# Regrouping the LSTM gate PSUM banks (gi / fo) and moving the output-gate and cell arithmetic in the per-step schedule of both layers

A Trainium2 kernel in raw Bass, reviewed for correctness before it was run.

## The reference

~~~python
import numpy as np
import jax
import jax.numpy as jnp
def _softmax(x, axis=-1):
    return jax.nn.softmax(x, axis=axis)
def _gelu(x):
    return jax.nn.gelu(x, approximate=True)
def _silu(x):
    return jax.nn.silu(x)
def _sigmoid(x):
    return jax.nn.sigmoid(x)
def _layernorm(x, axis=-1, eps=1e-05):
    m = jnp.mean(x, axis=axis, keepdims=True)
    v = jnp.var(x, axis=axis, keepdims=True)
    return (x - m) / jnp.sqrt(v + eps)
def _scatter_add(tgt, idx, src, axis=0):
    return tgt.at[idx].add(src)
def _segment_sum(src, seg, n):
    return jax.ops.segment_sum(src, seg, n)
kernel_name = 'mk_adaln_attn_ffn_d1_seqx_r8_466056'
def setup_inputs(seed: int=0):
    np.random.seed(seed)
    _w = jnp.asarray
    def _rec_inputs():
        import jax
        import jax.numpy as jnp
        _rk = jax.random.key(seed)
        x = -0.0003929 + 0.9999 * jax.random.normal(jax.random.fold_in(_rk, 1), (16, 128, 128), jnp.float32)
        _lenS = 128 - jax.random.randint(jax.random.fold_in(_rk, 7), (16,), 0, max(1, 128 // 4) + 1, jnp.int32)
        _lenS2 = 128 - jax.random.randint(jax.random.fold_in(_rk, 8), (16,), 0, max(1, 128 // 4) + 1, jnp.int32)
        cond_1024 = 0.00513981 + 1.0024 * jax.random.normal(jax.random.fold_in(_rk, 11), (16, 128), jnp.float32)
        return (x, cond_1024)
    x, cond_1024 = _rec_inputs()
    def _L0_cond_setup():
        import jax, jax.numpy as jnp
        import numpy as np
        D = 128
        H = 128
        key = jax.random.key(seed)
        k1, k2, k3, k4 = jax.random.split(key, 4)
        x = jax.random.normal(k1, (32, 64, D), dtype=jnp.float32)
        h0 = jax.random.normal(k2, (32, H), dtype=jnp.float32)
        Wx = jax.random.normal(k3, (D, 4 * H), dtype=jnp.float32) / jnp.sqrt(float(D))
        Wh = jax.random.normal(k4, (H, 4 * H), dtype=jnp.float32) / jnp.sqrt(float(H))
        b = jnp.zeros((4 * H,), dtype=jnp.float32)
        return {'x': x, 'h0': h0, 'Wx': Wx, 'Wh': Wh, 'b': b}
    _L0_cond_all = _L0_cond_setup()
    _L0_cond_in = {k: v for k, v in _L0_cond_all.items() if k in ('Wx', 'Wh', 'b')}
    del _L0_cond_all
    def _L0_attn_setup():
        import jax, jax.numpy as jnp
        import numpy as np
        import math
        IN_DIM = 128
        LATENT_DIM = 32
        OUT_DIM = 128
        def _kaiming(key, fan_out, fan_in):
            std = math.sqrt(2.0 / fan_in)
            return jax.random.normal(key, (fan_out, fan_in), dtype=jnp.float32) * std
        key = jax.random.key(seed)
        kx, kt, kp, kg = jax.random.split(key, 4)
        x = jax.random.normal(kx, (8, 512, IN_DIM), dtype=jnp.float32)
        W_theta = _kaiming(kt, LATENT_DIM, IN_DIM)
        W_phi = _kaiming(kp, LATENT_DIM, IN_DIM)
        W_g = _kaiming(kg, OUT_DIM, IN_DIM)
        return {'x': x, 'W_theta': W_theta, 'W_phi': W_phi, 'W_g': W_g}
    _L0_attn_all = _L0_attn_setup()
    _L0_attn_in = {k: v for k, v in _L0_attn_all.items() if k in ('W_theta', 'W_phi', 'W_g')}
    del _L0_attn_all
    def _L0_cond2_setup():
        import jax, jax.numpy as jnp
        import numpy as np
        import math
        N, T, D, H = (64, 64, 128, 128)
        key = jax.random.key(seed)
        k1, k2, k3, k4 = jax.random.split(key, 4)
        x = jax.random.normal(k1, (N, T, D), dtype=jnp.float32)
        h0 = jax.random.normal(k2, (N, H), dtype=jnp.float32)
        Wx = jax.random.normal(k3, (D, 4 * H), dtype=jnp.float32) / math.sqrt(D)
        Wh = jax.random.normal(k4, (H, 4 * H), dtype=jnp.float32) / math.sqrt(H)
        b = jnp.zeros((4 * H,), dtype=jnp.float32)
        return {'x': x, 'h0': h0, 'Wx': Wx, 'Wh': Wh, 'b': b}
    _L0_cond2_all = _L0_cond2_setup()
    _L0_cond2_in = {k: v for k, v in _L0_cond2_all.items() if k in ('Wx', 'Wh', 'b')}
    del _L0_cond2_all
    def _L0_ffn_setup():
        import jax, jax.numpy as jnp
        import numpy as np
        HIDDEN = 128
        INTER = 512
        key = jax.random.key(seed)
        k1, k2, k3, k4, k5 = jax.random.split(key, 5)
        hidden_states = jax.random.normal(k1, (4, 256, HIDDEN), dtype=jnp.float32)
        W1 = jax.random.normal(k2, (HIDDEN, INTER), dtype=jnp.float32) * (1.0 / np.sqrt(HIDDEN))
        b1 = jax.random.normal(k3, (INTER,), dtype=jnp.float32) * 0.02
        W2 = jax.random.normal(k4, (INTER, HIDDEN), dtype=jnp.float32) * (1.0 / np.sqrt(INTER))
        b2 = jax.random.normal(k5, (HIDDEN,), dtype=jnp.float32) * 0.02
        return {'hidden_states': hidden_states, 'W1': W1, 'b1': b1, 'W2': W2, 'b2': b2}
    _L0_ffn_all = _L0_ffn_setup()
    _L0_ffn_in = {k: v for k, v in _L0_ffn_all.items() if k in ('W1', 'b1', 'W2', 'b2')}
    del _L0_ffn_all
    return {'x': x, 'cond_1024': cond_1024, 'L0_cond_Wx': _L0_cond_in['Wx'], 'L0_cond_Wh': _L0_cond_in['Wh'], 'L0_cond_b': _L0_cond_in['b'], 'L0_attn_W_theta': _L0_attn_in['W_theta'], 'L0_attn_W_phi': _L0_attn_in['W_phi'], 'L0_attn_W_g': _L0_attn_in['W_g'], 'L0_cond2_Wx': _L0_cond2_in['Wx'], 'L0_cond2_Wh': _L0_cond2_in['Wh'], 'L0_cond2_b': _L0_cond2_in['b'], 'L0_ffn_W1': _L0_ffn_in['W1'], 'L0_ffn_b1': _L0_ffn_in['b1'], 'L0_ffn_W2': _L0_ffn_in['W2'], 'L0_ffn_b2': _L0_ffn_in['b2']}
def reference(x, cond_1024, L0_cond_Wx, L0_cond_Wh, L0_cond_b, L0_attn_W_theta, L0_attn_W_phi, L0_attn_W_g, L0_cond2_Wx, L0_cond2_Wh, L0_cond2_b, L0_ffn_W1, L0_ffn_b1, L0_ffn_W2, L0_ffn_b2):
    import jax
    import jax.numpy as jnp
    def _L0_cond_ref(x, h0, Wx, Wh, b):
        import jax, jax.numpy as jnp
        import numpy as np
        D = 128
        H = 128
        Hdim = h0.shape[1]
        x_proj = jnp.einsum('ntd,df->ntf', x, Wx) + b
        def step(carry, xp_t):
            prev_h, prev_c = carry
            h_bar = xp_t + prev_h @ Wh
            i = jax.nn.sigmoid(h_bar[:, 0:Hdim])
            f = jax.nn.sigmoid(h_bar[:, Hdim:2 * Hdim])
            o = jax.nn.sigmoid(h_bar[:, 2 * Hdim:3 * Hdim])
            g = jnp.tanh(h_bar[:, 3 * Hdim:4 * Hdim])
            next_c = f * prev_c + i * g
            next_h = o * jnp.tanh(next_c)
            return ((next_h, next_c), next_h)
        c0 = jnp.zeros_like(h0)
        xs = jnp.swapaxes(x_proj, 0, 1)
        _, hs = jax.lax.scan(step, (h0, c0), xs)
        return jnp.swapaxes(hs, 0, 1)
    def _L0_attn_ref(x, W_theta, W_phi, W_g):
        import jax, jax.numpy as jnp
        import numpy as np
        import math
        IN_DIM = 128
        LATENT_DIM = 32
        OUT_DIM = 128
        def _kaiming(key, fan_out, fan_in):
            std = math.sqrt(2.0 / fan_in)
            return jax.random.normal(key, (fan_out, fan_in), dtype=jnp.float32) * std
        theta_x = jnp.einsum('bnf,lf->bnl', x, W_theta)
        phi_x = jnp.einsum('bnf,lf->bnl', x, W_phi)
        fun_g_x = jnp.einsum('bnf,of->bno', x, W_g)
        scale = 1.0 / math.sqrt(IN_DIM)
        att = jnp.einsum('bnl,bml->bnm', theta_x, phi_x) * scale
        return jnp.einsum('bnm,bmo->bno', att, fun_g_x)
    def _L0_cond2_ref(x, h0, Wx, Wh, b):
        import jax, jax.numpy as jnp
        import numpy as np
        import math
        N, T, D, H = (64, 64, 128, 128)
        Hdim = h0.shape[1]
        c0 = jnp.zeros_like(h0)
        xW = jnp.einsum('ntd,dk->tnk', x, Wx) + b
        def step(carry, xw_t):
            prev_h, prev_c = carry
            a = xw_t + prev_h @ Wh
            i = jax.nn.sigmoid(a[:, :Hdim])
            f = jax.nn.sigmoid(a[:, Hdim:2 * Hdim])
            o = jax.nn.sigmoid(a[:, 2 * Hdim:3 * Hdim])
            g = jnp.tanh(a[:, 3 * Hdim:])
            next_c = f * prev_c + i * g
            next_h = o * jnp.tanh(next_c)
            return ((next_h, next_c), next_h)
        _, hs = jax.lax.scan(step, (h0, c0), xW)
        return jnp.transpose(hs, (1, 0, 2))
    def _L0_ffn_ref(hidden_states, W1, b1, W2, b2):
        import jax, jax.numpy as jnp
        import numpy as np
        HIDDEN = 128
        INTER = 512
        h = jax.nn.relu(jnp.einsum('bsh,hi->bsi', hidden_states, W1) + b1)
        return jnp.einsum('bsi,ih->bsh', h, W2) + b2
    x = x + _L0_attn_ref(_L0_cond_ref(x, cond_1024, L0_cond_Wx, L0_cond_Wh, L0_cond_b), L0_attn_W_theta, L0_attn_W_phi, L0_attn_W_g)
    x = x + _L0_ffn_ref(_L0_cond2_ref(x, cond_1024, L0_cond2_Wx, L0_cond2_Wh, L0_cond2_b), L0_ffn_W1, L0_ffn_b1, L0_ffn_W2, L0_ffn_b2)
    return x
_drawn_inputs = setup_inputs
def setup_inputs(seed=0):
    import zlib
    import numpy as np
    out = dict(_drawn_inputs(seed))
    spreads = {'L0_cond_b': (0.0, 0.1), 'L0_cond2_b': (0.0, 0.294)}
    factors = {'L0_ffn_b1': 4.233, 'L0_ffn_b2': 2.885}
    for name, (base, spread) in spreads.items():
        noise = np.random.default_rng([zlib.crc32(name.encode()), seed]).standard_normal(out[name].shape)
        drawn = base * np.exp(spread * noise) if base else spread * noise
        out[name] = jnp.asarray(drawn.astype(out[name].dtype))
    for name, factor in factors.items():
        out[name] = (out[name] * factor).astype(out[name].dtype)
    return out
~~~

## The kernel before

This version failed with a data race:

~~~text
PsumBankConflict: PSUM bank conflict (core 0): Activation READ(fig0) and the earlier PE WRITE(fig0) both use PSUM bank 0, partitions 0-31, and nothing orders them: the earlier instruction is PE instruction #51 and engine Activation is only synchronized with PE instructions through #45. Two engines may not access one 2048-byte PSUM bank within the same 32-partition quadrant at the same time, reads included and whether or not their bytes overlap (here partitions 0-127 on PE and 0-127 on Activation): the bank is one single-ported RAM per partition and the hardware does not arbitrate. On trn2 the NEFF runs to completion and NRT reports TRAINIUM_NC_ERROR_TYPE_PSUM_COLLISION (NRT_EXEC_COMPLETED_WITH_ERR, code 1004), a colliding read can return corrupted data and a colliding Activation or DVE write is mostly dropped; measured for every pairing of a PE write, an Activation read or write and a DVE read or write in one block, clean across quadrants and across banks. Order the two with a semaphore wait, or put them on different banks. (neuron-cc's scheduler fences such pairs, in a pass concourse does not run; Tile serializes the accesses to each PSUM bank.)
Prior Instruction I-302 :  PE Matmult out=[dt.float32@fig0_set+16:[[512, 128], [1, 16]]] in=[dt.float16@h_lo_set+240:[[256, 128], [1, 16]], dt.bfloat16@wh_parts1_set+1024:[[1536, 128], [1, 128]]] start_tensor_calc=False stop_tensor_calc=True tile_size=(128, 128) tile_position=(0, 0)  update:S[gi_ready1]++1
[cut]
~~~

~~~python
import math
from contextlib import ExitStack
import concourse.bass as bass
from concourse import mybir
def build(nc, x, cond, l1_wx, l1_wh, l1_b, w_theta, w_phi, w_g,
          l2_wx, l2_wh, l2_b, f_w1, f_b1, f_w2, f_b2, out):
    f32 = mybir.dt.float32
    bf16 = mybir.dt.bfloat16
    f16 = mybir.dt.float16
    ALU = mybir.AluOpType
    ACT = mybir.ActivationFunctionType
    NB, T, D = x.shape
    H = D
    LAT = w_theta.shape[0]
    P = 128
    CH = P // NB
    NCH = T // CH
    ITER = NCH // 2
    STEPS = 2 * CH
    NJ = f_w1.shape[1] // P
    WARM1 = [1, 1, 0, 2, 2, 2, 2, 2]
    WARM2 = [0, 0, 0, 0, 0, 0, 2, 3]
    GI, GF, GO, GG = range(4)
    FIG = [GG, GI, GG, GF]
    HS = 2.0 ** 14
    H_UNIT = 2.0 * HS
    SC_OUT = 1.0 / math.sqrt(D)
    ctx = ExitStack()
    with ctx:
        def sb(name, shape, dt=f32):
            return ctx.enter_context(nc.sbuf_tensor(name, shape, dt))
        def ps(name):
            return ctx.enter_context(nc.psum_tensor(name, [P, 512], f32))
        def sem(name):
            return ctx.enter_context(nc.semaphore(name))
        x_rows = sb("x_rows", [P, 2, D])
        xT = sb("xT", [P, NCH + 1, P])
        x2T = sb("x2T", [P, NCH + 1, P])
        xin = sb("xin", [P, 2, P])
        xres = sb("xres", [P, 2, P])
        ident = sb("ident", [P, P])
        ones = sb("ones", [P, P])
        wx = [sb(f"wx{n}", [P, 4 * H]) for n in (1, 2)]
        wh = [sb(f"wh{n}", [P, 4 * H]) for n in (1, 2)]
        bias = [sb(f"bias{n}", [P, 4 * H]) for n in (1, 2)]
        cond_rows = sb("cond_rows", [NB, H])
        h0 = sb("h0", [P, NB])
        wh_parts = [sb(f"wh_parts{n}", [P, 3, 4 * H], bf16) for n in (1, 2)]
        wh_rest = [sb(f"wh_rest{n}", [P, 4 * H]) for n in (1, 2)]
        wtp = sb("wtp", [P, 2, D])
        wg_rows = sb("wg_rows", [P, D])
        proj = sb("proj", [P, 2, D])
        w1 = sb("w1", [P, NJ * P])
        w2 = sb("w2", [P, NJ, D])
        b1 = sb("b1", [P, NJ])
        b2 = sb("b2", [P, D])
        scan_in = sb("scan_in", [P, NB, 6])
        ftanh = sb("ftanh", [P, NB])
        c_half = sb("c_half", [P, NB])
        ogate = sb("ogate", [P, NB])
        ogate1 = sb("ogate1", [P, NB])
        h_hi = sb("h_hi", [P, STEPS, NB], f16)
        h_lo = sb("h_lo", [P, STEPS, NB], f16)
        warm = sb("warm", [P, 1])
        warm_w = sb("warm_w", [P, P], bf16)
        warm_x = sb("warm_x", [P, 512], bf16)
        ring = sb("ring", [P, STEPS, NB])
        hist = sb("hist", [P, NCH, P])
        rows = sb("rows", [P, 2, 2 * D])
        rows_t = sb("rows_t", [P, NB, 2 * D])
        pb = sb("pb", [P, NB, D])
        relu = sb("relu", [P, NJ, P])
        y_sb = sb("y_sb", [P, 2, D])
        fig = [ps("fig0"), ps("fig1")]
        ob = [ps("ob0"), ps("ob1")]
        cell = ps("cell")
        bankU, bankV, bankY = ps("bankU"), ps("bankV"), ps("bankY")
        c_scan = cell[:, 0:3 * NB]
        c_psum = c_scan.rearrange("p (b k) -> p b k", k=3)[:, :, 2]
        tanhc = cell[:, 4 * NB:5 * NB]
        s_id = sem("s_id")
        s_w2l = sem("s_w2l")
        s_x0 = sem("s_x0")
        rows_loaded = [sem("rows_loaded0"), sem("rows_loaded1")]
        x_tr = sem("x_tr")
        x_cp = sem("x_cp")
        cond_tr = sem("cond_tr")
        wtp_cleared = sem("wtp_cleared")
        bias1_cleared = sem("bias1_cleared")
        s_attn_w = sem("s_attn_w")
        proj_mm = sem("proj_mm")
        s_const = sem("s_const")
        wx_ready = sem("wx_ready")
        wh_ready = sem("wh_ready")
        bias_ready = sem("bias_ready")
        s_wx1 = sem("s_wx1")
        s_wh1 = sem("s_wh1")
        s_b1 = sem("s_b1")
        s_setA = sem("s_setA")
        s_setB = sem("s_setB")
        h0_done = sem("h0_done")
        bankY_read = sem("bankY_read")
        f_ready = [sem("f_ready1"), sem("f_ready2")]
        gi_ready = [sem("gi_ready1"), sem("gi_ready2")]
        o_ready = [sem("o_ready1"), sem("o_ready2")]
        f_done = [sem("f_done1"), sem("f_done2")]
        gi_done = [sem("gi_done1"), sem("gi_done2")]
        tanh_done = [sem("tanh_done1"), sem("tanh_done2")]
        kept_done = [sem("kept_done1"), sem("kept_done2")]
        c_ready = [sem("c_ready1"), sem("c_ready2")]
        h_ready = [sem("h_ready1"), sem("h_ready2")]
        hi_ready = [sem("hi_ready1"), sem("hi_ready2")]
        lo_ready = [sem("lo_ready1"), sem("lo_ready2")]
        s_part = [sem("s_part1"), sem("s_part2")]
        hist_done = sem("hist_done")
        rows_ready = sem("rows_ready")
        rows_moved = [sem("rows_moved0"), sem("rows_moved1")]
        outer_ready = sem("outer_ready")
        pb_kept = sem("pb_kept")
        attn_ready = sem("attn_ready")
        x2_first = sem("x2_first")
        x2_done = sem("x2_done")
        xin_loaded = [sem("xin_loaded0"), sem("xin_loaded1")]
        xres_loaded = [sem("xres_loaded0"), sem("xres_loaded1")]
        xp_done = sem("xp_done")
        u_ready = sem("u_ready")
        relu_done = sem("relu_done")
        y_ready = sem("y_ready")
        y_copied = sem("y_copied")
        y_stored = [sem("y_stored0"), sem("y_stored1")]
        block = ctx.enter_context(nc.Block())
        def gate_cols(g):
            return slice(g * H, (g + 1) * H)
        x_ctb = x.rearrange("b (c t) d -> c t b d", t=CH)
        out_tb = out.rearrange("b (c t) d -> c t b d", t=CH)
        def split_wh(eng, e, layer):
            done, w, parts, rest = s_part[layer], wh[layer], wh_parts[layer], wh_rest[layer]
            e.tensor_scalar(parts[:, 0, :], w[:], 1.0 / H_UNIT, None, ALU.mult).then_inc(done, 1)
            eng.wait_ge(done, 1)
            if layer == 0:
                e.scalar_tensor_tensor(out=rest[:], in0=w[:], scalar=1.0 / H_UNIT, in1=parts[:, 0, :],
                                       op0=ALU.mult, op1=ALU.subtract).then_inc(done, 1)
            else:
                e.tensor_scalar(rest[:], w[:], 1.0 / H_UNIT, None, ALU.mult).then_inc(done, 1)
                eng.wait_ge(done, 2)
                e.tensor_tensor(out=rest[:], in0=rest[:], in1=parts[:, 0, :], op=ALU.subtract).then_inc(done, 1)
            eng.wait_ge(done, 2 + layer)
            e.tensor_copy(parts[:, 1, :], rest[:]).then_inc(done, 1)
            eng.wait_ge(done, 3 + layer)
            e.tensor_tensor(out=parts[:, 2, :], in0=rest[:], in1=parts[:, 1, :], op=ALU.subtract).then_inc(done, 1)
        def start_h(layer):
            nc.vector.memset(h_hi[:, STEPS - 1, :], 0.0).then_inc(hi_ready[layer], 1)
            nc.vector.memset(h_lo[:, STEPS - 1, :], 0.0).then_inc(lo_ready[layer], 1)
            nc.vector.memset(c_half[:], 0.0)
        @block.sync
        def _(sp):
            sp.dma_start(x_rows[:, 0, :], x_ctb[0]).then_inc(rows_loaded[0], 16)
            sp.dma_start(cond_rows[:], cond).then_inc(s_x0, 16)
            sp.dma_start(x_rows[:, 1, :], x_ctb[1]).then_inc(rows_loaded[1], 16)
            sp.sem_inc(rows_moved[0], 32)
            sp.sem_inc(rows_moved[1], 16)
            def move_rows(c, slot):
                sp.wait_ge(bankY_read, c + 3)
                sp.dma_start(rows_t[c * CH:(c + 1) * CH, :, :], rows[:, slot, :]).then_inc(rows_moved[slot], 16)
            for c in range(NCH):
                if c < NCH - 1:
                    sp.wait_ge(x_tr, c + 1)
                    sp.dma_start(x_rows[:, c % 2, :], x_ctb[min(c + 2, NCH - 1)]).then_inc(rows_loaded[c % 2], 16)
                if c >= 1:
                    move_rows(c - 1, c % 2)
            move_rows(NCH - 1, 0)
            sp.wait_ge(x2_done, NB // 4)
            sp.wait_ge(s_setB, 1)
            sp.dma_start(xres[:, 1, :], x2T[:, NCH, :]).then_inc(xres_loaded[1], 16)
            sp.sem_inc(y_stored[0], 16)
            sp.sem_inc(y_stored[1], 32)
            def bring(i, half):
                c = i * 2 + half
                if not (isinstance(c, int) and c == 0):
                    sp.wait_ge(y_ready, c)
                sp.dma_start(xres[:, half:half + 1, :], x2T[:, bass.ds(c, 1), :]).then_inc(xres_loaded[half], 16)
                if not (isinstance(c, int) and c == 0):
                    sp.wait_ge(xp_done, c)
                sp.dma_start(xin[:, 1 - half:2 - half, :], x2T[:, bass.ds(c + 1, 1), :]).then_inc(xin_loaded[1 - half], 16)
            def store(c, slot, count):
                sp.wait_ge(y_copied, count + 1)
                sp.dma_start(out_tb[c], y_sb[:, slot, :]).then_inc(y_stored[slot], 16)
            bring(0, 0)
            bring(0, 1)
            store(0, 0, 2)
            with sp.Fori(1, ITER) as i:
                bring(i, 0)
                c1 = sp.snap(i * 2 - 1)
                sp.wait_ge(y_copied, c1 + 3)
                sp.dma_start(out_tb[bass.ds(c1, 1)].rearrange("o t b d -> (o t) b d"), y_sb[:, 1, :]).then_inc(y_stored[1], 16)
                bring(i, 1)
                c2 = sp.snap(i * 2)
                sp.wait_ge(y_copied, c2 + 3)
                sp.dma_start(out_tb[bass.ds(c2, 1)].rearrange("o t b d -> (o t) b d"), y_sb[:, 0, :]).then_inc(y_stored[0], 16)
            store(NCH - 1, 1, NCH + 1)
            for slot in range(2):
                sp.wait_ge(y_stored[slot], 16 * (NCH // 2 + 1 + slot))
        SETB = 1 + 3 + 1
        @block.gpsimd
        def _(pool):
            nc.gpsimd.memset(ident[:], 0.0).then_inc(s_id, 1)
            pool.wait_ge(s_id, 1)
            nc.gpsimd.affine_select(out=ident[:], in_=ident[:], compare_op=ALU.not_equal, fill=1.0, base=0,
                                    pattern=[[-1, P]], channel_multiplier=1).then_inc(s_id, 1)
            nc.gpsimd.memset(wtp[:], 0.0).then_inc(wtp_cleared, 1)
            pool.wait_ge(wtp_cleared, 1)
            pool.dma_start(wtp[0:LAT, 0, :], w_theta).then_inc(s_attn_w, 16)
            pool.dma_start(wtp[0:LAT, 1, :], w_phi).then_inc(s_attn_w, 16)
            pool.dma_start(wg_rows[:], w_g).then_inc(s_attn_w, 16)
            nc.gpsimd.memset(bias[1][:], 0.0).then_inc(s_setA, 1)
            pool.wait_ge(s_setA, 1)
            pool.dma_start(bias[1][0:1, :], l2_b.unsqueeze(0)).then_inc(s_w2l, 16)
            pool.dma_start(wx[1][:], l2_wx).then_inc(s_w2l, 16)
            pool.dma_start(wh[1][:], l2_wh).then_inc(s_w2l, 16)
            pool.dma_start(w1[:], f_w1).then_inc(s_w2l, 16)
            pool.dma_start(w2[:], f_w2.rearrange("(j p) d -> p j d", p=P)).then_inc(s_w2l, 16)
            pool.dma_start(b1[:], f_b1.rearrange("(j p) -> p j", p=P), allow_slow_non_contiguous=True).then_inc(s_w2l, 16)
            pool.dma_start(b2[:], f_b2.unsqueeze(0).broadcast_to([P, D])).then_inc(s_w2l, 16)
            nc.gpsimd.memset(x2T[:, NCH, :], 0.0).then_inc(s_setB, 1)
            pool.wait_ge(s_w2l, 112)
            for w in (wx[1], wh[1], bias[1]):
                nc.gpsimd.tensor_scalar(w[:, gate_cols(GG)], w[:, gate_cols(GG)], 2.0, None, ALU.mult).then_inc(s_setB, 1)
            nc.gpsimd.tensor_scalar(w1[:], w1[:], 1.0 / H_UNIT, None, ALU.mult).then_inc(s_setB, 1)
            pool.wait_ge(s_setB, SETB)
            split_wh(pool, nc.gpsimd, 1)
        OUTER_BANKS = [bankU, cell, bankV, bankY]
        @block.tensor
        def _(pe):
            BLOCKS = range(5)
            def gate_of(k):
                return (FIG + [GO])[k]
            def gate_out(p, k):
                if k == 4:
                    return ob[p][:, 0:P]
                return fig[p][:, :].rearrange("p (t k b) -> p t k b", k=4, b=NB)[:, :, k, :]
            def moving(tile, k):
                return tile if k == 4 else tile.rearrange("p (t b) -> p t b", b=NB)
            def bias_gate(layer, p, k):
                return nc.tensor.matmul(gate_out(p, k), bias[layer][:, gate_cols(gate_of(k))], moving(ones[:, :], k),
                                        start=k in (0, 4), stop=False, skip_group_check=True)
            def project_gate(layer, p, k, tile):
                return nc.tensor.matmul(gate_out(p, k), wx[layer][:, gate_cols(gate_of(k))], moving(tile, k),
                                        start=False, stop=False, skip_group_check=True)
            def keep_warm(bank, n):
                for _ in range(n):
                    nc.tensor.matmul(bank[:, :], warm_w[:], warm_x[:], start=True, stop=True)
            def initial(layer):
                for k in BLOCKS:
                    dst = ob[0][:, 0:NB] if k == 4 else fig[0][:, k * NB:k * NB + NB]
                    nc.tensor.matmul(dst, wh[layer][:, gate_cols(gate_of(k))], h0[:], start=False, stop=True,
                                     skip_group_check=True)
            def step(layer, s, count):
                p, t = s // CH, s % CH
                def passes(h, gs):
                    for g in gs:
                        h_s = h[:, (s - 1) % STEPS, :]
                        if g == GO:
                            dst = ob[p][:, NB * t:NB * t + NB]
                        elif g == GG:
                            dst = fig[p][:, 4 * NB * t:4 * NB * (t + 1)].rearrange("p (k b) -> p k b", k=4)[:, 0:3:2, :]
                            h_s = h_s.unsqueeze(1).broadcast_to([P, 2, NB])
                        else:
                            c0 = (4 * t + FIG.index(g)) * NB
                            dst = fig[p][:, c0:c0 + NB]
                        for part in range(3):
                            last = nc.tensor.matmul(dst, wh_parts[layer][:, part, gate_cols(g)], h_s,
                                                    start=False, stop=True, skip_group_check=True)
                    return last
                pe.wait_ge(hi_ready[layer], count)
                passes(h_hi, [GF, GG, GI])
                pe.wait_ge(lo_ready[layer], count)
                passes(h_lo, [GF]).then_inc(f_ready[layer], 1)
                passes(h_lo, [GG, GI]).then_inc(gi_ready[layer], 1)
                passes(h_hi, [GO])
                passes(h_lo, [GO]).then_inc(o_ready[layer], 1)
            pe.wait_ge(s_id, 2)
            pe.wait_ge(rows_loaded[0], 16)
            nc.tensor.transpose(bankU[:, 0:P], x_rows[:, 0, :], ident[:]).then_inc(x_tr, 1)
            pe.wait_ge(s_x0, 16)
            nc.tensor.transpose(bankY[:, 0:NB], cond_rows[:], ident[0:NB, 0:NB]).then_inc(cond_tr, 1)
            pe.wait_ge(s_const, 2)
            keep_warm(bankV, 14)
            pe.wait_ge(bias_ready, 1)
            for k in BLOCKS:
                bias_gate(0, 0, k)
            pe.wait_ge(h0_done, 1)
            pe.wait_ge(wh_ready, 1)
            initial(0)
            pe.wait_ge(x_cp, 1)
            pe.wait_ge(wx_ready, 1)
            for k in BLOCKS:
                project_gate(0, 0, k, xT[:, 0, :])
            pe.wait_ge(s_attn_w, 48)
            nc.tensor.matmul(bankY[:, 0:P], wtp[:, 1, :], wtp[:, 0, :], start=True, stop=True)
            nc.tensor.transpose(bankY[:, P:2 * P], wg_rows[:], ident[:]).then_inc(proj_mm, 1)
            pe.wait_ge(s_part[0], 4)
            def row_products(half):
                nc.tensor.matmul(bankY[:, 0:2 * D], ring[:, CH * half:CH * half + CH, :].rearrange("p t b -> p (t b)"),
                                 proj[:].rearrange("p a n -> p (a n)"), start=True, stop=True).then_inc(rows_ready, 1)
            with pe.Fori(0, ITER) as i:
                for s in range(STEPS):
                    p, t = s // CH, s % CH
                    step(0, s, i * STEPS + (s + 1))
                    if t == 0:
                        pe.wait_ge(rows_loaded[1 - p], i * 16 + 16 * (p + 1))
                        nc.tensor.transpose(bankU[:, 0:P], x_rows[:, 1 - p, :], ident[:]).then_inc(x_tr, 1)
                        pe.wait_ge(bankY_read, i * 2 + (p + 1))
                        row_products(1 - p)
                    if t in (1, 2):
                        for k in ((0, 1), (2, 3, 4))[t - 1]:
                            bias_gate(0, 1 - p, k)
                    if t == 3:
                        pe.wait_ge(x_cp, i * 2 + (p + 2))
                    if t >= 3:
                        rhs = xT[:, bass.ds(i * 2 + (p + 1), 1), :].rearrange("p c n -> p (c n)")
                        project_gate(0, 1 - p, t - 3, rhs)
                    keep_warm(bankV, WARM1[t])
            pe.wait_ge(h_ready[0], T)
            pe.wait_ge(bankY_read, NCH + 1)
            row_products(1)
            pe.wait_ge(s_setB, SETB)
            for k in BLOCKS:
                bias_gate(1, 0, k)
            initial(1)
            keep_warm(bankV, 4)
            pe.wait_ge(bankY_read, NCH + 2)
            pe.wait_ge(hist_done, NCH)
            pe.wait_ge(rows_moved[1], 16 * (ITER + 1))
            pe.wait_ge(rows_moved[0], 16 * (ITER + 2))
            def outer_pair(q):
                if q >= len(OUTER_BANKS):
                    pe.wait_ge(pb_kept, q - len(OUTER_BANKS) + 1)
                for k in range(2):
                    last = nc.tensor.matmul(OUTER_BANKS[q % len(OUTER_BANKS)][:, P * k:P * k + P],
                                            rows_t[:, 2 * q + k, 0:D], rows_t[:, 2 * q + k, D:2 * D],
                                            start=True, stop=True)
                last.then_inc(outer_ready, 1)
            hist_b = hist[:].rearrange("p c (t b) -> p b (c t)", b=NB)
            def attend_pair(q):
                pe.wait_ge(pb_kept, q + 1)
                if q >= 4 and q % 2 == 0:
                    pe.wait_ge(x2_done, q // 2 - 1)
                for k in range(2):
                    c0 = P * (2 * (q % 2) + k)
                    last = nc.tensor.matmul((fig[1], ob[1])[q // 2 % 2][:, c0:c0 + P], pb[:, 2 * q + k, :],
                                            hist_b[:, 2 * q + k, :], start=True, stop=True)
                last.then_inc(attn_ready, 1)
            PAIRS = NB // 2
            for q in range(PAIRS + 2):
                if q < PAIRS:
                    outer_pair(q)
                if q >= 2:
                    attend_pair(q - 2)
            pe.wait_ge(x2_first, NB // 4)
            for k in BLOCKS:
                last = project_gate(1, 0, k, x2T[:, 0, :])
            last.then_inc(xp_done, 1)
            pe.wait_ge(s_part[1], 5)
            def ffn_up(half, j):
                return nc.tensor.matmul(bankU[:, P * j:P * j + P],
                                        w1[:, j * P:j * P + P],
                                        ring[:, CH * half:CH * half + CH, :].rearrange("p t b -> p (t b)"),
                                        start=True, stop=True)
            def ffn_down(j):
                return nc.tensor.matmul(bankY[:, 0:D], relu[:, j, :], w2[:, j, :], start=False, stop=(j == NJ - 1))
            def residual(half):
                return nc.tensor.matmul(bankY[:, 0:D], xres[:, half, :], ident[:], start=True, stop=False)
            with pe.Fori(0, ITER) as i:
                for s in range(STEPS):
                    p, t = s // CH, s % CH
                    step(1, s, i * STEPS + (s + 1))
                    c = i * 2 + p
                    if t == 0:
                        for j in range(2):
                            ffn_up(1 - p, j)
                    if t == 1:
                        for j in range(2, 4):
                            last = ffn_up(1 - p, j)
                        last.then_inc(u_ready, 1)
                    if t == 2:
                        pe.wait_ge(xres_loaded[1 - p], i * 16 + 16)
                        pe.wait_ge(y_copied, c + 1)
                        residual(1 - p)
                    if t == 4:
                        pe.wait_ge(relu_done, c * 4 + 2)
                        ffn_down(0)
                        ffn_down(1)
                    if t == 5:
                        pe.wait_ge(relu_done, c * 4 + 4)
                        ffn_down(2)
                        ffn_down(3).then_inc(y_ready, 1)
                    for k in {0: [0], 1: [1], 2: [2, 3], 3: [4]}.get(t, []):
                        bias_gate(1, 1 - p, k)
                    if t == 3:
                        pe.wait_ge(xin_loaded[1 - p], i * 16 + 16)
                    for k in {3: [0, 1], 4: [2], 5: [3], 6: [4]}.get(t, []):
                        last = project_gate(1, 1 - p, k, xin[:, 1 - p, :])
                    if t == 6:
                        last.then_inc(xp_done, 1)
                    keep_warm(bankV, WARM2[t])
            pe.wait_ge(xres_loaded[1], 16 * (ITER + 1))
            pe.wait_ge(y_copied, NCH + 1)
            residual(1)
            pe.wait_ge(h_ready[1], T)
            for j in range(4):
                last = ffn_up(1, j)
            last.then_inc(u_ready, 1)
            for j in range(4):
                pe.wait_ge(relu_done, 4 * NCH + 1 + j)
                last = ffn_down(j)
            last.then_inc(y_ready, 1)
        @block.scalar
        def _(act):
            act.dma_start(wh[0][:], l1_wh).then_inc(s_wh1, 16)
            act.dma_start(wx[0][:], l1_wx).then_inc(s_wx1, 16)
            act.wait_ge(bias1_cleared, 1)
            act.dma_start(bias[0][0:1, :], l1_b.unsqueeze(0)).then_inc(s_b1, 16)
            act.wait_ge(s_id, 2)
            nc.scalar.activation(warm[:], ident[:, 0:1], ACT.Tanh)
            act.wait_ge(x_tr, 1)
            nc.scalar.copy(xT[:, 0, :], bankU[:, 0:P]).then_inc(x_cp, 1)
            act.wait_ge(cond_tr, 1)
            nc.scalar.copy(h0[:], bankY[:, 0:NB]).then_inc(h0_done, 1)
            act.wait_ge(proj_mm, 1)
            nc.scalar.mul(proj[:, 0, :], bankY[:, 0:P], SC_OUT / H_UNIT ** 2)
            nc.scalar.mul(proj[:, 1, :], bankY[:, P:2 * P], 1.0 / H_UNIT).then_inc(bankY_read, 1)
            def step(layer, s, n):
                p, t = s // CH, s % CH
                n1 = n + 1
                block = fig[p][:, 4 * NB * t:4 * NB * (t + 1)].rearrange("p (k b) -> p k b", b=NB)
                act.wait_ge(f_ready[layer], n1)
                nc.scalar.activation(ftanh[:], block[:, 3, :], ACT.Tanh, scale=0.5).then_inc(f_done[layer], 1)
                act.wait_ge(gi_ready[layer], n1)
                nc.scalar.activation(scan_in[:, :, 1:4].rearrange("p b k -> p k b"), block[:, 0:3, :], ACT.Tanh,
                                     scale=0.5).then_inc(gi_done[layer], 1)
                act.wait_ge(o_ready[layer], n1)
                nc.scalar.activation(ogate[:], ob[p][:, NB * t:NB * t + NB], ACT.Tanh,
                                     scale=0.5).then_inc(tanh_done[layer], 1)
                act.wait_ge(tanh_done[layer], n * 3 + 1)
                nc.scalar.activation(ogate1[:], ogate[:], ACT.Identity, bias=HS, scale=HS).then_inc(tanh_done[layer], 1)
                act.wait_ge(c_ready[layer], n1)
                nc.scalar.activation(tanhc, c_psum, ACT.Tanh,
                                     scale=0.5).then_inc(tanh_done[layer], 1)
            def keep_rows(slot, i, c):
                act.wait_ge(rows_moved[slot], i * 16 + 16)
                act.wait_ge(rows_ready, c + 1)
                nc.scalar.copy(rows[:, slot, :], bankY[:, 0:2 * D]).then_inc(bankY_read, 1)
            with act.Fori(0, ITER) as i:
                for s in range(STEPS):
                    step(0, s, i * STEPS + s)
                    p, t = s // CH, s % CH
                    if t == 1:
                        c = act.snap(i * 2 + (p + 1))
                        act.wait_ge(x_tr, i * 2 + (p + 2))
                        nc.scalar.copy(xT[:, bass.ds(c, 1), :].rearrange("p c n -> p (c n)"),
                                       bankU[:, 0:P]).then_inc(x_cp, 1)
                    if t == 2:
                        keep_rows(p, i, i * 2 + p)
            keep_rows(0, ITER, NCH)
            for q in range(NB // 2):
                act.wait_ge(outer_ready, q + 1)
                nc.scalar.copy(pb[:, 2 * q:2 * q + 2, :].rearrange("p a n -> p (a n)"),
                               OUTER_BANKS[q % len(OUTER_BANKS)][:, 0:2 * D]).then_inc(pb_kept, 1)
            with act.Fori(0, ITER) as i:
                for s in range(STEPS):
                    step(1, s, i * STEPS + s)
        @block.vector
        def _(dve):
            nc.vector.memset(bias[0][:], 0.0).then_inc(bias1_cleared, 1)
            nc.vector.memset(ones[:], 1.0).then_inc(s_const, 1)
            nc.vector.memset(warm_w[:], 1.0)
            nc.vector.memset(warm_x[:], 1.0).then_inc(s_const, 1)
            nc.vector.memset(ring[:, CH:STEPS, :], 0.0)
            nc.vector.memset(scan_in[:, :, 0], 0.0)
            nc.vector.memset(scan_in[:, :, 4], 1.0)
            start_h(0)
            dve.wait_ge(s_wh1, 16)
            nc.vector.tensor_scalar(wh[0][:, gate_cols(GG)], wh[0][:, gate_cols(GG)], 2.0, None,
                                    ALU.mult).then_inc(wh_ready, 1)
            dve.wait_ge(s_b1, 16)
            nc.vector.tensor_scalar(bias[0][:, gate_cols(GG)], bias[0][:, gate_cols(GG)], 2.0, None,
                                    ALU.mult).then_inc(bias_ready, 1)
            dve.wait_ge(s_wx1, 16)
            nc.vector.tensor_scalar(wx[0][:, gate_cols(GG)], wx[0][:, gate_cols(GG)], 2.0, None,
                                    ALU.mult).then_inc(wx_ready, 1)
            dve.wait_ge(wh_ready, 1)
            split_wh(dve, nc.vector, 0)
            def step(layer, s, n):
                n1 = n + 1
                dve.wait_ge(f_done[layer], n1)
                nc.vector.scalar_tensor_tensor(out=scan_in[:, :, 5], in0=ftanh[:], scalar=1.0, in1=c_half[:],
                                               op0=ALU.add, op1=ALU.mult).then_inc(kept_done[layer], 1)
                dve.wait_ge(gi_done[layer], n1)
                dve.wait_ge(kept_done[layer], n1)
                pairs = scan_in[:].rearrange("p b k -> p (b k)")
                nc.vector.tensor_tensor_scan(c_scan, pairs[:, 0:6 * NB:2], pairs[:, 1:6 * NB:2], 0.0,
                                             ALU.mult, ALU.add).then_inc(c_ready[layer], 1)
                dve.wait_ge(c_ready[layer], n1)
                nc.vector.tensor_scalar(c_half[:], c_psum, 0.5, None, ALU.mult)
                dve.wait_ge(tanh_done[layer], n * 3 + 3)
                nc.vector.tensor_tensor(out=h_hi[:, s, :], in0=ogate1[:], in1=tanhc,
                                        op=ALU.mult).then_inc(hi_ready[layer], 1)
                nc.vector.tensor_tensor(out=ring[:, s, :], in0=ogate1[:], in1=tanhc,
                                        op=ALU.mult).then_inc(h_ready[layer], 1)
                dve.wait_ge(h_ready[layer], n1)
                nc.vector.tensor_tensor(out=h_lo[:, s, :], in0=ring[:, s, :], in1=h_hi[:, s, :],
                                        op=ALU.subtract).then_inc(lo_ready[layer], 1)
            with dve.Fori(0, ITER) as i:
                for s in range(STEPS):
                    step(0, s, i * STEPS + s)
                    p, t = s // CH, s % CH
                    if t == CH - 1:
                        c = dve.snap(i * 2 + p)
                        nc.vector.tensor_copy(hist[:, bass.ds(c, 1), :].rearrange("p c n -> p (c n)"),
                                              ring[:, CH * p:CH * p + CH, :].rearrange("p t b -> p (t b)")
                                              ).then_inc(hist_done, 1)
            dve.wait_ge(lo_ready[0], T + 1)
            start_h(1)
            xb = xT[:, 0:NCH, :].rearrange("p c (t b) -> p b c t", b=NB)
            x2b = x2T[:, 0:NCH, :].rearrange("p c (t b) -> p b c t", b=NB)
            for q in range(NB // 4):
                dve.wait_ge(attn_ready, 2 * q + 2)
                o = (fig[1], ob[1])[q % 2][:, :].rearrange("p (b n) -> p b n", b=4)
                b4 = slice(4 * q, 4 * q + 4)
                nc.vector.tensor_tensor(out=x2b[:, b4, 0, :], in0=o[:, :, 0:CH], in1=xb[:, b4, 0, :],
                                        op=ALU.add).then_inc(x2_first, 1)
                nc.vector.tensor_tensor(out=x2b[:, b4, 1:NCH, :],
                                        in0=o[:, :, CH:T].rearrange("p b (c t) -> p b c t", t=CH),
                                        in1=xb[:, b4, 1:NCH, :], op=ALU.add).then_inc(x2_done, 1)
            dve.wait_ge(s_setB, SETB)
            dve.sem_inc(y_copied, 1)
            def relu_block(j):
                nc.vector.tensor_scalar(relu[:, j, :], bankU[:, P * j:P * j + P],
                                        b1[:, j:j + 1], 0.0, ALU.add, ALU.max).then_inc(relu_done, 1)
            with dve.Fori(0, ITER) as i:
                for s in range(STEPS):
                    p, t = s // CH, s % CH
                    step(1, s, i * STEPS + s)
                    c = i * 2 + p
                    if t == 2:
                        dve.wait_ge(u_ready, c + 1)
                        relu_block(0)
                        relu_block(1)
                    if t == 3:
                        relu_block(2)
                        relu_block(3)
                    if t == 6:
                        dve.wait_ge(y_stored[1 - p], i * 16 + 16)
                        dve.wait_ge(y_ready, c + 1)
                        nc.vector.tensor_tensor(out=y_sb[:, 1 - p, :], in0=bankY[:, 0:D], in1=b2[:],
                                                op=ALU.add).then_inc(y_copied, 1)
            for j in range(4):
                if j == 0:
                    dve.wait_ge(u_ready, NCH + 1)
                relu_block(j)
            dve.wait_ge(y_stored[1], 16 * ITER + 16)
            dve.wait_ge(y_ready, NCH + 1)
            nc.vector.tensor_tensor(out=y_sb[:, 1, :], in0=bankY[:, 0:D], in1=b2[:], op=ALU.add).then_inc(y_copied, 1)
_INS = ['x', 'cond_1024', 'L0_cond_Wx', 'L0_cond_Wh', 'L0_cond_b', 'L0_attn_W_theta', 'L0_attn_W_phi', 'L0_attn_W_g',
        'L0_cond2_Wx', 'L0_cond2_Wh', 'L0_cond2_b', 'L0_ffn_W1', 'L0_ffn_b1', 'L0_ffn_W2', 'L0_ffn_b2']
def kernel(**inputs):
    import numpy as _np
    import concourse.bacc as _bacc
    from concourse import mybir as _mybir
    from concourse.bass_utils import run_bass_kernel_spmd as _run
    nc = _bacc.Bacc("TRN2", target_bir_lowering=False, num_devices=1)
    arrays, args = {}, []
    for name in _INS:
        a = _np.ascontiguousarray(inputs[name])
        arrays[f"in_{name}_dram"] = a
        args.append(nc.dram_tensor(f"in_{name}_dram", a.shape, _mybir.dt.from_np(a.dtype), kind="ExternalInput").ap())
    x = inputs['x']
    out = nc.dram_tensor("out_0_dram", tuple(x.shape), _mybir.dt.float32, kind="ExternalOutput").ap()
    build(nc, *args, out)
    r = _run(nc, [arrays], core_ids=[0])
    return r.results[0]["out_0_dram"]
~~~

## The change

The four gates of each LSTM step are laid out in two pairs of PSUM banks. `gi` holds the doubled candidate gate and the input gate, and `fo` holds the forget and output gates, so ScalarE can read the forget gate while TensorE finishes the candidate and input gates in the other bank. TensorE returns to `fo` for the low-part output-gate pass only after the forget gate has been read. The output gate's scale and shift moves from ScalarE to VectorE, where it overlaps the tanh of the cell. The halved cell state is computed after that tanh, so the two engines take turns on the `cell` bank.

~~~diff
--- before.py
+++ after.py
@@ -20,9 +20,9 @@
     NJ = f_w1.shape[1] // P
     WARM1 = [1, 1, 0, 2, 2, 2, 2, 2]
     WARM2 = [0, 0, 0, 0, 0, 0, 2, 3]
     GI, GF, GO, GG = range(4)
-    FIG = [GG, GI, GG, GF]
+    BLOCKS = [GG, GI, GG, GF, GO]
     HS = 2.0 ** 14
     H_UNIT = 2.0 * HS
     SC_OUT = 1.0 / math.sqrt(D)
     ctx = ExitStack()
@@ -56,10 +56,10 @@
         b2 = sb("b2", [P, D])
         scan_in = sb("scan_in", [P, NB, 6])
         ftanh = sb("ftanh", [P, NB])
         c_half = sb("c_half", [P, NB])
+        otanh = sb("otanh", [P, NB])
         ogate = sb("ogate", [P, NB])
-        ogate1 = sb("ogate1", [P, NB])
         h_hi = sb("h_hi", [P, STEPS, NB], f16)
         h_lo = sb("h_lo", [P, STEPS, NB], f16)
         warm = sb("warm", [P, 1])
         warm_w = sb("warm_w", [P, P], bf16)
@@ -70,10 +70,10 @@
         rows_t = sb("rows_t", [P, NB, 2 * D])
         pb = sb("pb", [P, NB, D])
         relu = sb("relu", [P, NJ, P])
         y_sb = sb("y_sb", [P, 2, D])
-        fig = [ps("fig0"), ps("fig1")]
-        ob = [ps("ob0"), ps("ob1")]
+        gi = [ps("gi0"), ps("gi1")]
+        fo = [ps("fo0"), ps("fo1")]
         cell = ps("cell")
         bankU, bankV, bankY = ps("bankU"), ps("bankV"), ps("bankY")
         c_scan = cell[:, 0:3 * NB]
         c_psum = c_scan.rearrange("p (b k) -> p b k", k=3)[:, :, 2]
@@ -105,8 +105,10 @@
         o_ready = [sem("o_ready1"), sem("o_ready2")]
         f_done = [sem("f_done1"), sem("f_done2")]
         gi_done = [sem("gi_done1"), sem("gi_done2")]
         tanh_done = [sem("tanh_done1"), sem("tanh_done2")]
+        o_done = [sem("o_done1"), sem("o_done2")]
+        ogate_done = [sem("ogate_done1"), sem("ogate_done2")]
         kept_done = [sem("kept_done1"), sem("kept_done2")]
         c_ready = [sem("c_ready1"), sem("c_ready2")]
         h_ready = [sem("h_ready1"), sem("h_ready2")]
         hi_ready = [sem("hi_ready1"), sem("hi_ready2")]
@@ -230,54 +232,51 @@
             split_wh(pool, nc.gpsimd, 1)
         OUTER_BANKS = [bankU, cell, bankV, bankY]
         @block.tensor
         def _(pe):
-            BLOCKS = range(5)
-            def gate_of(k):
-                return (FIG + [GO])[k]
             def gate_out(p, k):
-                if k == 4:
-                    return ob[p][:, 0:P]
-                return fig[p][:, :].rearrange("p (t k b) -> p t k b", k=4, b=NB)[:, :, k, :]
+                if k >= 3:
+                    return fo[p][:, P * (k - 3):P * (k - 2)]
+                return gi[p][:, 0:3 * P].rearrange("p (t k b) -> p t k b", k=3, b=NB)[:, :, k, :]
             def moving(tile, k):
-                return tile if k == 4 else tile.rearrange("p (t b) -> p t b", b=NB)
+                return tile if k >= 3 else tile.rearrange("p (t b) -> p t b", b=NB)
             def bias_gate(layer, p, k):
-                return nc.tensor.matmul(gate_out(p, k), bias[layer][:, gate_cols(gate_of(k))], moving(ones[:, :], k),
-                                        start=k in (0, 4), stop=False, skip_group_check=True)
+                return nc.tensor.matmul(gate_out(p, k), bias[layer][:, gate_cols(BLOCKS[k])], moving(ones[:, :], k),
+                                        start=k in (0, 3), stop=False, skip_group_check=True)
             def project_gate(layer, p, k, tile):
-                return nc.tensor.matmul(gate_out(p, k), wx[layer][:, gate_cols(gate_of(k))], moving(tile, k),
+                return nc.tensor.matmul(gate_out(p, k), wx[layer][:, gate_cols(BLOCKS[k])], moving(tile, k),
                                         start=False, stop=False, skip_group_check=True)
             def keep_warm(bank, n):
                 for _ in range(n):
                     nc.tensor.matmul(bank[:, :], warm_w[:], warm_x[:], start=True, stop=True)
             def initial(layer):
-                for k in BLOCKS:
-                    dst = ob[0][:, 0:NB] if k == 4 else fig[0][:, k * NB:k * NB + NB]
-                    nc.tensor.matmul(dst, wh[layer][:, gate_cols(gate_of(k))], h0[:], start=False, stop=True,
+                for k in range(5):
+                    dst = gi[0][:, k * NB:k * NB + NB] if k < 3 else fo[0][:, P * (k - 3):P * (k - 3) + NB]
+                    nc.tensor.matmul(dst, wh[layer][:, gate_cols(BLOCKS[k])], h0[:], start=False, stop=True,
                                      skip_group_check=True)
             def step(layer, s, count):
                 p, t = s // CH, s % CH
                 def passes(h, gs):
                     for g in gs:
                         h_s = h[:, (s - 1) % STEPS, :]
-                        if g == GO:
-                            dst = ob[p][:, NB * t:NB * t + NB]
+                        if g in (GF, GO):
+                            c0 = P * (g == GO) + NB * t
+                            dst = fo[p][:, c0:c0 + NB]
                         elif g == GG:
-                            dst = fig[p][:, 4 * NB * t:4 * NB * (t + 1)].rearrange("p (k b) -> p k b", k=4)[:, 0:3:2, :]
+                            dst = gi[p][:, 3 * NB * t:3 * NB * (t + 1)].rearrange("p (k b) -> p k b", k=3)[:, 0:3:2, :]
                             h_s = h_s.unsqueeze(1).broadcast_to([P, 2, NB])
                         else:
-                            c0 = (4 * t + FIG.index(g)) * NB
-                            dst = fig[p][:, c0:c0 + NB]
+                            dst = gi[p][:, 3 * NB * t + NB:3 * NB * t + 2 * NB]
                         for part in range(3):
                             last = nc.tensor.matmul(dst, wh_parts[layer][:, part, gate_cols(g)], h_s,
                                                     start=False, stop=True, skip_group_check=True)
                     return last
                 pe.wait_ge(hi_ready[layer], count)
-                passes(h_hi, [GF, GG, GI])
+                passes(h_hi, [GF, GG, GI, GO])
                 pe.wait_ge(lo_ready[layer], count)
                 passes(h_lo, [GF]).then_inc(f_ready[layer], 1)
                 passes(h_lo, [GG, GI]).then_inc(gi_ready[layer], 1)
-                passes(h_hi, [GO])
+                pe.wait_ge(f_done[layer], count)
                 passes(h_lo, [GO]).then_inc(o_ready[layer], 1)
             pe.wait_ge(s_id, 2)
             pe.wait_ge(rows_loaded[0], 16)
             nc.tensor.transpose(bankU[:, 0:P], x_rows[:, 0, :], ident[:]).then_inc(x_tr, 1)
@@ -285,16 +284,16 @@
             nc.tensor.transpose(bankY[:, 0:NB], cond_rows[:], ident[0:NB, 0:NB]).then_inc(cond_tr, 1)
             pe.wait_ge(s_const, 2)
             keep_warm(bankV, 14)
             pe.wait_ge(bias_ready, 1)
-            for k in BLOCKS:
+            for k in range(5):
                 bias_gate(0, 0, k)
             pe.wait_ge(h0_done, 1)
             pe.wait_ge(wh_ready, 1)
             initial(0)
             pe.wait_ge(x_cp, 1)
             pe.wait_ge(wx_ready, 1)
-            for k in BLOCKS:
+            for k in range(5):
                 project_gate(0, 0, k, xT[:, 0, :])
             pe.wait_ge(s_attn_w, 48)
             nc.tensor.matmul(bankY[:, 0:P], wtp[:, 1, :], wtp[:, 0, :], start=True, stop=True)
             nc.tensor.transpose(bankY[:, P:2 * P], wg_rows[:], ident[:]).then_inc(proj_mm, 1)
@@ -323,9 +322,9 @@
             pe.wait_ge(h_ready[0], T)
             pe.wait_ge(bankY_read, NCH + 1)
             row_products(1)
             pe.wait_ge(s_setB, SETB)
-            for k in BLOCKS:
+            for k in range(5):
                 bias_gate(1, 0, k)
             initial(1)
             keep_warm(bankV, 4)
             pe.wait_ge(bankY_read, NCH + 2)
@@ -346,9 +345,9 @@
                 if q >= 4 and q % 2 == 0:
                     pe.wait_ge(x2_done, q // 2 - 1)
                 for k in range(2):
                     c0 = P * (2 * (q % 2) + k)
-                    last = nc.tensor.matmul((fig[1], ob[1])[q // 2 % 2][:, c0:c0 + P], pb[:, 2 * q + k, :],
+                    last = nc.tensor.matmul((gi[1], fo[1])[q // 2 % 2][:, c0:c0 + P], pb[:, 2 * q + k, :],
                                             hist_b[:, 2 * q + k, :], start=True, stop=True)
                 last.then_inc(attn_ready, 1)
             PAIRS = NB // 2
             for q in range(PAIRS + 2):
@@ -356,9 +355,9 @@
                     outer_pair(q)
                 if q >= 2:
                     attend_pair(q - 2)
             pe.wait_ge(x2_first, NB // 4)
-            for k in BLOCKS:
+            for k in range(5):
                 last = project_gate(1, 0, k, x2T[:, 0, :])
             last.then_inc(xp_done, 1)
             pe.wait_ge(s_part[1], 5)
             def ffn_up(half, j):
@@ -431,19 +430,17 @@
             nc.scalar.mul(proj[:, 1, :], bankY[:, P:2 * P], 1.0 / H_UNIT).then_inc(bankY_read, 1)
             def step(layer, s, n):
                 p, t = s // CH, s % CH
                 n1 = n + 1
-                block = fig[p][:, 4 * NB * t:4 * NB * (t + 1)].rearrange("p (k b) -> p k b", b=NB)
                 act.wait_ge(f_ready[layer], n1)
-                nc.scalar.activation(ftanh[:], block[:, 3, :], ACT.Tanh, scale=0.5).then_inc(f_done[layer], 1)
+                nc.scalar.activation(ftanh[:], fo[p][:, NB * t:NB * t + NB], ACT.Tanh, scale=0.5).then_inc(f_done[layer], 1)
                 act.wait_ge(gi_ready[layer], n1)
-                nc.scalar.activation(scan_in[:, :, 1:4].rearrange("p b k -> p k b"), block[:, 0:3, :], ACT.Tanh,
+                nc.scalar.activation(scan_in[:, :, 1:4].rearrange("p b k -> p k b"),
+                                     gi[p][:, 3 * NB * t:3 * NB * (t + 1)].rearrange("p (k b) -> p k b", k=3), ACT.Tanh,
                                      scale=0.5).then_inc(gi_done[layer], 1)
                 act.wait_ge(o_ready[layer], n1)
-                nc.scalar.activation(ogate[:], ob[p][:, NB * t:NB * t + NB], ACT.Tanh,
-                                     scale=0.5).then_inc(tanh_done[layer], 1)
-                act.wait_ge(tanh_done[layer], n * 3 + 1)
-                nc.scalar.activation(ogate1[:], ogate[:], ACT.Identity, bias=HS, scale=HS).then_inc(tanh_done[layer], 1)
+                nc.scalar.activation(otanh[:], fo[p][:, P + NB * t:P + NB * t + NB], ACT.Tanh,
+                                     scale=0.5).then_inc(o_done[layer], 1)
                 act.wait_ge(c_ready[layer], n1)
                 nc.scalar.activation(tanhc, c_psum, ACT.Tanh,
                                      scale=0.5).then_inc(tanh_done[layer], 1)
             def keep_rows(slot, i, c):
@@ -499,15 +496,17 @@
                 dve.wait_ge(kept_done[layer], n1)
                 pairs = scan_in[:].rearrange("p b k -> p (b k)")
                 nc.vector.tensor_tensor_scan(c_scan, pairs[:, 0:6 * NB:2], pairs[:, 1:6 * NB:2], 0.0,
                                              ALU.mult, ALU.add).then_inc(c_ready[layer], 1)
-                dve.wait_ge(c_ready[layer], n1)
+                dve.wait_ge(o_done[layer], n1)
+                nc.vector.tensor_scalar(ogate[:], otanh[:], HS, HS, ALU.mult, ALU.add).then_inc(ogate_done[layer], 1)
+                dve.wait_ge(ogate_done[layer], n1)
+                dve.wait_ge(tanh_done[layer], n1)
+                nc.vector.tensor_tensor(out=h_hi[:, s, :], in0=ogate[:], in1=tanhc,
+                                        op=ALU.mult).then_inc(hi_ready[layer], 1)
+                nc.vector.tensor_tensor(out=ring[:, s, :], in0=ogate[:], in1=tanhc,
+                                        op=ALU.mult).then_inc(h_ready[layer], 1)
                 nc.vector.tensor_scalar(c_half[:], c_psum, 0.5, None, ALU.mult)
-                dve.wait_ge(tanh_done[layer], n * 3 + 3)
-                nc.vector.tensor_tensor(out=h_hi[:, s, :], in0=ogate1[:], in1=tanhc,
-                                        op=ALU.mult).then_inc(hi_ready[layer], 1)
-                nc.vector.tensor_tensor(out=ring[:, s, :], in0=ogate1[:], in1=tanhc,
-                                        op=ALU.mult).then_inc(h_ready[layer], 1)
                 dve.wait_ge(h_ready[layer], n1)
                 nc.vector.tensor_tensor(out=h_lo[:, s, :], in0=ring[:, s, :], in1=h_hi[:, s, :],
                                         op=ALU.subtract).then_inc(lo_ready[layer], 1)
             with dve.Fori(0, ITER) as i:
@@ -524,9 +523,9 @@
             xb = xT[:, 0:NCH, :].rearrange("p c (t b) -> p b c t", b=NB)
             x2b = x2T[:, 0:NCH, :].rearrange("p c (t b) -> p b c t", b=NB)
             for q in range(NB // 4):
                 dve.wait_ge(attn_ready, 2 * q + 2)
-                o = (fig[1], ob[1])[q % 2][:, :].rearrange("p (b n) -> p b n", b=4)
+                o = (gi[1], fo[1])[q % 2][:, :].rearrange("p (b n) -> p b n", b=4)
                 b4 = slice(4 * q, 4 * q + 4)
                 nc.vector.tensor_tensor(out=x2b[:, b4, 0, :], in0=o[:, :, 0:CH], in1=xb[:, b4, 0, :],
                                         op=ALU.add).then_inc(x2_first, 1)
                 nc.vector.tensor_tensor(out=x2b[:, b4, 1:NCH, :],
~~~

## The check

The check is the build for the chip, then a run in the instruction-level simulator with its race detector on. The run must end, and the outputs must be finite and agree with the reference within bounds. The ways it can end:

A. it passes
B. a data race: two accesses to the same memory (SBUF, PSUM or DRAM) that nothing orders, a PSUM bank conflict among them
C. a semaphore race: a wait that different increments can meet, or an increment or clear that is not ordered with a wait and can change what the wait sees
D. deadlock or hang: instructions wait on each other for ever, whether the build finds the cycle, the simulator stops, or the run times out
E. NaN or inf turns up in an output or on the way
F. wrong values: finite, but they differ from the reference by more than the check allows
G. a read of memory that was never written or still holds another tile's data, or an access out of bounds
H. the build refuses the kernel: no space, an operand or instruction that the hardware rules do not allow, or a check of the builder such as low-precision accumulation
I. the chip stops the program with an error

## The review, before the run

**Gate banks within a step.** By the Trainium skill's PSUM page, two engines may not touch one bank and quadrant at once, even on disjoint columns, so order has to hold per bank.
- `passes(h_hi, [GF, GG, GI, GO])` writes both banks before `f_ready`.
- After `f_ready`, ACT reads `fo[p]` while PE writes only `gi[p]`.
- After `gi_ready`, ACT reads `gi[p]`. PE passes `pe.wait_ge(f_done[layer], count)` before `passes(h_lo, [GO])` writes `fo[p]`.
- ACT reads the output gate after `o_ready`. PE's next write to bank p waits for `hi_ready`, which DVE raises after `tanh_done`, and that follows all three ACT reads.
- The bias and projection matmuls in between go to bank `1 - p`.

**`cell` bank.** The scan writes it, and ACT waits `c_ready` before reading `c_psum` and writing `tanhc`. DVE next touches the bank after `dve.wait_ge(tanh_done[layer], n1)`.
- The explicit `c_ready` wait before `c_half` is gone. ACT's instruction waited for `c_ready`, so `tanh_done` carries the scan's completion back to DVE.
- `c_half` is now issued after the instruction that raises `h_ready`, so PE's `h_ready[0] >= T` no longer covers that read. `outer_pair(1)` overwrites `cell` only after `hist_done >= NCH`. The last hist copy follows `c_half` in DVE order, so this holds.
- `c_half` is read in the next step. The chain is `h_lo` (later on DVE) → `lo_ready` → PE → `f_ready` → ACT → `f_done` → DVE. This is the longest transitive chain.

**Counts.** `tanh_done` now gets one increment per step, against a wait of `n1`; the old count was three. `o_done`, `ogate_done` and `f_done` also get one each. PE's `count` is `i*16+s+1`, equal to `n1`. PE waits for `f_done` after issuing the matmul that raises `f_ready`, so there is no cycle. `hi_ready` and `lo_ready` start at 1 from `start_h`, which matches.

**Written bits.** `start=k in (0, 3)` clears each bank once. Blocks 1 and 2 in `gi` and block 4 in `fo` then land on clear bits and overwrite.
- Layer 0 issues 0, 1 and then 2, 3, 4. Layer 1 issues 0; 1; 2, 3; 4.
- Block 3 always precedes block 4, and both precede their projections.

**Layout.** `gi` uses columns 48t + 16k + b, 384 in all. `[:, 0:3:2, :]` selects blocks 0 and 2, and the input gate is at 48t+16. `fo` uses 16t + b, plus 128 for the output gate. The `initial`, bias, projection, step and ACT views agree. Eight 2 KiB banks fill PSUM exactly, and no `fig`, `ob` or `ogate1` name remains.

**Attention reuse of `gi[1]` and `fo[1]`.**
- All 512 columns are written before DVE reads them.
- `x2_first >= 4` does not cover the last DVE read of `fo[1]`. The first later write there is bias block 3 at t = 2, after `hi_ready[1] >= 3`.
- `gi[1]` is rewritten at t = 0. Its last read (q = 2) precedes the fourth `x2_first` in DVE order.

**Other counts checked.**
- `rows_moved` ends at 160 and 144 against the same waits.
- `bankY_read` reaches 18.
- `rows_loaded` reaches 144 and 128.
- `y_copied` reaches 18 before the last store.
- `y_stored` reaches 144 and 160.
- `relu_done` reaches 68.
- Single-slot DMA semaphores are waited on before their next DMA starts.

**Numerics.** The scan gives g, then (1+ti)g, then 2ig + 2fc, so `c_psum` is 2c and `c_half` is c. `ogate` = HS(1+to), so |h·2^15| ≤ 32768 fits fp16. Each multiply has only one PSUM input.

**Least trusted.** The earlier version stopped in its first step, so everything after that is unproved by a run. Two places deserve the least trust. One is the `c_half` read, ordered only transitively. The other is `scan_in`, where ACT writes slots 1–3 while DVE writes slot 5. Those bytes are disjoint but interleaved, so this needs exact overlap tests.

Chances: A 0.86, B 0.06, C 0.01, D 0.02, E 0.01, F 0.02, G 0.01, H 0.01, I 0.00.

Forecast: A

## The result

The version passed the check.

## Why

**What the earlier run fixes.** The report names a PE write to `fig0` as instruction #51 and says Activation is synchronised only through #45. PE engine instructions before the first loop, waits left out, are 2 transposes, 14 warm-up matmuls, 5 bias, 5 initial, 5 projection and 2 for `proj`, which makes 33. The first step adds 9 high-part matmuls and 3 low-part forget matmuls, reaching 45, where `f_ready` rises. Six more for candidate and input gates reach 51. The conflict was therefore in the first step: ScalarE read the forget gate in the bank where TensorE was still writing the other two gates.

**Gate banks now.** The forget gate is in `fo[p]`, and the six matmuls after `f_ready` write `gi[p]`, so ScalarE and TensorE are in different banks. The output gate shares `fo[p]`. Its high part is issued before `f_ready`, in `passes(h_hi, [GF, GG, GI, GO])`. Its low part waits behind `pe.wait_ge(f_done[layer], count)`. Without that wait, the low-part write would meet the forget-gate read in one bank, a conflict of the reported kind (not run). The wait cannot close a cycle: PE has already issued the matmul that raises `f_ready`, and ACT needs nothing later from PE to raise `f_done`.

**The cell bank.** Before the change, DVE read `c_psum` for `c_half` directly after `c_ready`. ACT read `c_psum` and wrote `tanhc` after the same semaphore. Both lie in `cell`, and nothing ordered them. Now `c_half` follows `dve.wait_ge(tanh_done[layer], n1)`, so ACT has left the bank. Within a layer, ACT next enters it only after the next `c_ready`, which DVE raises later. Leaving `c_half` in its old place would probably have given a second bank conflict (not run). The earlier report shows only the `fig0` conflict.

**The late `c_half`.** The next step reads it only after `f_done`. That chain runs from `h_lo`, which DVE issues after `c_half`, through `lo_ready`, PE, `f_ready` and ACT. At the end of layer one, PE overwrites `cell` only after `pe.wait_ge(hist_done, NCH)`, whose last increment follows the last `c_half` on DVE.

**New scratch tiles.** DVE reads `otanh` into `ogate` and waits on `ogate_done` before using it. ACT overwrites `otanh` one step later, after `o_ready`. PE reaches that only past `hi_ready`, which DVE raises after its read.

**Written bits.** `start=k in (0, 3)` clears each bank once per fill. Had the old `(0, 4)` stayed, block 4 would have cleared the bits under the forget gate's bias, and the next forget-gate matmul onto those columns, the projection or in the first fill's first 16 columns the initial one, would then have overwritten that bias. On a chip the result would be wrong values with no error (not run).

**Counts.** `tanh_done` rises once per step and the wait is `n1`. Keeping `n * 3 + 3` would have asked for 3 where the first step supplies 1 (not run).

**Not settled.** The pass covers the whole change at once. No run isolates the bank regrouping, the `c_half` move or the transfer of the output-gate scaling to DVE. No speed is shown.

## On a chip

The simulator pass does not show that the bank ordering holds on silicon, where the Trainium skill's PSUM page says colliding reads return wrong data and colliding writes are mostly dropped. The ScalarE activation page gives `tanh` a 4 ULP table budget, and nothing shown says how that error travels through 128 recurrent steps on a chip. No chip run is shown.

## The review in hindsight

The forecast was right. The deciding step was walking each gate bank between semaphores: "ACT reads `fo[p]` while PE writes only `gi[p]`", then the `f_done` wait before the low-part output gate. The second was noticing that the dropped `c_ready` wait is still carried by `tanh_done`, and following `c_half` to both its next reader and the `outer_pair(1)` overwrite of `cell`.

There is one real gap. The review gives `o_done` and `ogate_done` a count but never traces the reuse of `otanh`, which ACT overwrites each step after a DVE read. It is safe through `hi_ready`, PE and `o_ready`, but that needed a line.

It also states that the earlier version "stopped in its first step" without counting. The numbers #45 and #51 in the report match a count of PE instructions exactly and would have supported it.

Both places it trusted least, the transitive `c_half` chain and the interleaved `scan_in` slots, passed in the run.

## What to carry to other kernels

When a PSUM bank conflict is repaired by regrouping tiles, list for each bank and each interval between semaphores which engines touch it, because disjoint columns do not help. Check the other banks for the same pattern, since a report may show only the first conflict. After regrouping, recheck which matmul carries the start flag in each bank: a second start clears the written bits of a group already open in the same bank and quadrants. When an instruction moves later, follow its result to the next reader and its source to the next writer, as an older wait may no longer cover it.
